# A change to a kernel

A Trainium2 kernel in raw Bass. Each change is traced through the code before it is run; then its result is given, and at the end why.

## The inputs

From the reference program:

~~~python
kernel_name = 'mk_conv_attn_hybrid_d2_conv_nchw256_r4_1123e7'
~~~

The reference program's inputs, by name, type and shape:

~~~text
x: float32 [4, 64, 16, 16]
L0_conv_g: float32 [64]
L0_conv_w_qkv: float32 [384, 64]
L0_conv_w_out: float32 [64, 128]
L0_conv_b_out: float32 [64]
L1_attn_W_qkv: float32 [64, 192]
L1_attn_b_qkv: float32 [192]
L1_attn_W_out: float32 [64, 64]
L1_attn_b_out: float32 [64]
L1_ffn_Wg: float32 [64, 8]
L1_ffn_bg: float32 [8]
L1_ffn_W1: float32 [8, 64, 256]
L1_ffn_b1: float32 [8, 256]
L1_ffn_W2: float32 [8, 256, 64]
L1_ffn_b2: float32 [8, 64]
~~~

## The kernel

This version passes the check below.

~~~python
from contextlib import ExitStack
import concourse.bass as bass
from concourse import mybir
F32 = mybir.dt.float32
F32R = mybir.dt.float32r
BF16 = mybir.dt.bfloat16
U32 = mybir.dt.uint32
ALU = mybir.AluOpType
ACT = mybir.ActivationFunctionType
AX = mybir.AxisListType
P = 128
MASKED = -1e30
PLAN = (
    ("square", 0, (0, 1, 3, 13), ()),
    ("var", 0, (2, 4, 7, 20), ((0,), (1,), (2,), (5,))),
    ("ln", 0, (5, 8, 17, 26), ()),
    ("r", 0, (6, 11, 19, 28), ()),
    ("r2", 0, (10, 15, 24, 30), ()),
    ("xr", 0, (9, 14, 23, 31), ()),
    ("xn", 0, (12, 18, 27, 39), ()),
    ("project", 0, (16, 29, 35, 46), ((3, 4), (4, 3), (2, 0), (6, 7))),
    ("q", 0, (21, 33, 37, 48), ()),
    ("k", 0, (22, 36, 42, 49), ()),
    ("scores", 0, (25, 40, 50, 53), ((0, 6), (6, 2), (4, 2), (6, 0))),
    ("max0", 0, (32, 44, 52, 57), ()),
    ("max1", 0, (34, 45, 54, 61), ()),
    ("turn", 0, (38, 56, 60, 66), ((4,), (5,), (5,), (0,))),
    ("shift", 0, (41, 59, 64, 72), ()),
    ("again", 0, (43, 63, 70, 81), ((4, 0), (6, 2), (6, 4), (4, 6))),
    ("exp0", 0, (47, 67, 74, 88), ()),
    ("exp1", 0, (51, 69, 78, 92), ()),
    ("den", 0, (55, 75, 85, 98), ((4,), (3,), (0,), (6,))),
    ("num", 0, (58, 77, 91, 106), ()),
    ("inv", 0, (62, 80, 95, 111), ()),
    ("weigh", 0, (65, 83, 100, 115), ()),
    ("out", 0, (68, 89, 104, 118), ((1,), (1,), (7,), (1,))),
    ("resid", 0, (71, 93, 107, 122), ()),
    ("center", 1, (73, 96, 110, 124), ((2,), (1,), (0,), (4,))),
    ("square", 1, (76, 99, 114, 127), ()),
    ("var", 1, (79, 102, 116, 130), ()),
    ("ln", 1, (82, 103, 119, 133), ()),
    ("r", 1, (84, 105, 121, 135), ()),
    ("r2", 1, (86, 108, 128, 137), ()),
    ("xr", 1, (87, 109, 123, 138), ()),
    ("xn", 1, (90, 112, 132, 139), ()),
    ("project", 1, (94, 120, 140, 143), ((4, 5), (6, 7), (1, 0), (5, 4))),
    ("q", 1, (101, 125, 142, 145), ()),
    ("k", 1, (97, 129, 144, 148), ()),
    ("scores", 1, (113, 134, 147, 157), ((4, 2), (6, 2), (6, 0), (2, 0))),
    ("max0", 1, (117, 141, 150, 160), ()),
    ("max1", 1, (126, 146, 151, 161), ()),
    ("turn", 1, (131, 152, 155, 164), ((1,), (6,), (7,), (3,))),
    ("shift", 1, (136, 154, 158, 168), ()),
    ("again", 1, (149, 159, 167, 174), ((2, 4), (6, 4), (6, 0), (4, 6))),
    ("exp0", 1, (153, 163, 172, 179), ()),
    ("exp1", 1, (156, 165, 173, 181), ()),
    ("num", 1, (162, 170, 180, 184), ((2,), (3,), (0,), (3,))),
    ("den", 1, (166, 175, 183, 189), ()),
    ("inv", 1, (169, 176, 186, 193), ()),
    ("weigh", 1, (171, 178, 190, 197), ()),
    ("out", 1, (177, 182, 195, 203), ((2,), (1,), (6,), (0,))),
    ("resid", 1, (185, 187, 202, 207), ()),
    ("center", 2, (188, 191, 206, 211), ((2,), (1,), (3,), (6,))),
    ("square", 2, (192, 196, 210, 215), ()),
    ("var", 2, (194, 199, 214, 219), ()),
    ("ln", 2, (198, 201, 216, 225), ()),
    ("r", 2, (200, 205, 220, 227), ()),
    ("r2", 2, (208, 213, 223, 228), ()),
    ("xr", 2, (204, 209, 224, 229), ()),
    ("xn", 2, (212, 217, 226, 232), ()),
    ("gate", 2, (218, 222, 230, 234), ((7,), (2,), (7,), (2,))),
    ("logits", 2, (221, 231, 233, 235), ()),
)
def hybrid_block(nc, x, g0, wqkv0, wout0, bout0, wqkv1, bqkv1, wout1, bout1, wg, bg, w1, b1, w2, b2, out):
    B, C, HH, WW = x.shape
    T = HH * WW
    H = 4
    D0 = wqkv0.shape[0] // 3 // H
    D1 = wqkv1.shape[1] // 3 // H
    E, _, F = w1.shape
    KT = T // P
    FT = F // P
    NK = E * FT
    TT = B * T // P
    TH = TT // 2
    HALF = B * T // 2
    assert (B, C, T, H, D0, D1, E, F) == (4, 64, 256, 4, 32, 16, 8, 256)
    SCALE = (float(D0) ** -0.5, float(D1) ** -0.5)
    EPS = (1e-12, 1e-5, 1e-5)
    GN_EPS = 1e-5
    L1 = T + P
    ROW = (0, D1)
    ORDER = [(step, l, b, banks[b] if banks else ()) for _, step, l, b, banks in
             sorted((place[b], step, l, b, banks) for step, l, place, banks in PLAN for b in range(B))]
    seat, nth, follows = {}, {}, {}
    holder, kinds = [None] * 8, {}
    def take(key, first, n=1):
        kind = key[0:2]
        seat[key] = first
        nth[key] = kinds.get(kind, 0)
        kinds[kind] = nth[key] + 1
        follows[key] = sorted({k for k in holder[first:first + n] if k is not None}, key=str)
        for i in range(first, first + n):
            holder[i] = key
    take(("prep_g", 0), 0)
    take(("prep_t", 0), 2, 2)
    for step, l, b, banks in ORDER:
        if step in ("center", "var") and banks:
            take(("norm", l, b), banks[0])
        elif step == "project":
            take(("yq", l, b), banks[0])
            take(("yk", l, b), banks[1])
        elif step in ("scores", "again"):
            for p in range(2):
                take(("s" if step == "scores" else "t", l, b, p), banks[p], 2)
        elif step == "turn":
            take(("turn", l, b), banks[0])
        elif step in ("den", "num") and banks:
            take(("pv", l, b), banks[0])
        elif step == "out":
            take(("o", l, b), banks[0])
        elif step == "gate":
            take(("logits", l, b), banks[0])
    for k in range(NK):
        take(("h", 0, k), 2 * (k % 3), 2)
    take(("gate_t", 0), 7)
    for e in range(E):
        take(("y", 0, e), 6 + e % 2)
    with ExitStack() as ctx:
        def sb(name, shape, dt=F32):
            return ctx.enter_context(nc.sbuf_tensor(name, shape, dt))
        sems = {}
        def sem(name):
            if name not in sems:
                sems[name] = ctx.enter_context(nc.semaphore(name))
            return sems[name]
        bank = ctx.enter_context(nc.psum_tensor("bank", [P, 8, 512], F32))
        def ps(key, lo=0, hi=512, p0=0, p1=P, i=0):
            return bank[p0:p1, seat[key] + i, lo:hi]
        def two(key, lo=0, hi=512):
            return bank[:, seat[key]:seat[key] + 2, lo:hi]
        def full(key):
            return sem(f"full_{key[0]}{key[1]}")
        def free(key):
            return sem(f"free_{key[0]}{key[1]}")
        def claim(pe, key):
            for k in follows[key]:
                pe.wait_ge(free(k), nth[k] + 1)
        def filled(eng, key):
            eng.wait_ge(full(key), nth[key] + 1)
        def emptied(eng, key):
            eng.wait_ge(free(key), nth[key] + 1)
        X = sb("x", [P, B, T])
        dev = sb("dev", [P, B, T])
        sq = sb("sq", [P, B, T])
        rs2 = sb("rs2", [P, B, T])
        xr = sb("xr", [P, B, T])
        XN = sb("xn", [P, B, T])
        Q = sb("q", [P, B, L1])
        Q2 = sb("q2", [P, B, T])
        K = sb("k", [P, B, L1])
        V1 = sb("v1", [P, B, KT, H, 32])
        mx = [sb(f"mx{l}", [P, B, KT, H, 32]) for l in range(2)]
        mrow = sb("mrow", [P, B, T], F32R)
        pr = sb("pr", [P, B, H, KT * T])
        den = sb("den", [P, B, T])
        rden = sb("rden", [P, B, T])
        dr = sb("dr", [P, B, T])
        att = sb("att", [P, B, T])
        ident = sb("ident", [P, P])
        identb = sb("identb", [P, P], BF16)
        cmask = sb("cmask", [P, 2, P], BF16)
        still = sb("still", [P, 512], BF16)
        onesf = sb("onesf", [P, 32])
        onesr = sb("onesr", [P, P], F32R)
        avg = sb("avg", [P, P])
        centering = sb("centering", [P, P])
        pairs = sb("pairs", [P, P])
        eps = sb("eps", [P, 3])
        iota = sb("iota", [P, E])
        st6 = sb("st6", [P, B, 6])
        mv = sb("mv", [P, B, 2])
        gt = sb("gt", [P, 6, B])
        grow = sb("grow", [P, C])
        wq0 = sb("wq0", [P, 3, C])
        wg0 = sb("wg0", [P, 3, 2, C])
        w0t = sb("w0t", [P, 3, P])
        wo0 = sb("wo0", [P, P])
        wo0t = sb("wo0t", [P, P])
        bcol = sb("bcol", [P, 2])
        w_raw = sb("w_raw", [P, 3 * C])
        wgate = sb("wgate", [P, E])
        w_qk = sb("w_qk", [P, 2, H, 32])
        bqkv = sb("bqkv", [P, 3])
        wo1t = sb("wo1t", [P, 2, C])
        w1_sb = sb("w1_sb", [P, E, F])
        w2_sb = sb("w2_sb", [P, NK, C])
        b1_raw = sb("b1_raw", [NK, P])
        b2_raw = sb("b2_raw", [E, 2, C])
        b1c = sb("b1c", [P, NK])
        b2c = sb("b2c", [P, E])
        bgate = sb("bgate", [P, E])
        lg = sb("lg", [P, TT, E])
        m8 = sb("m8", [P, TT, 8])
        i8 = sb("i8", [P, TT, 8], U32)
        i2 = sb("i2", [P, 2, TT])
        df = sb("df", [P, TT])
        th = sb("th", [P, TT])
        wt = sb("wt", [P, 2, TT])
        eq = sb("eq", [P, 2, TT, E])
        wd = sb("wd", [P, TH, H, 32])
        wT = sb("wT", [P, HALF])
        hid = sb("hid", [P, 4, 2, HALF])
        wc = sb("wc", [P, 2, HALF])
        yw = sb("yw", [P, 2, HALF])
        acc = sb("acc", [P, HALF])
        ld = {n: sem("ld_" + n) for n in ("x", "a", "g", "b", "c", "w1", "w2")}
        stored = sem("stored")
        zeroed = sem("zeroed")
        consts = sem("consts")
        padded = sem("padded")
        still_set = sem("still_set")
        cst = sem("cst")
        stats = sem("stats")
        link = sem("group_chain")
        gact = sem("gact")
        prep_v = sem("prep_v")
        prep_a = sem("prep_a")
        wqk_set = sem("wqk_set")
        vbias = sem("vbias")
        S = {(n, l): sem(f"{n}{l}") for l in range(3) for n in ("dev", "sq", "lnv", "r0", "rs2", "xr", "t2", "xn")}
        S |= {(n, l): sem(f"{n}{l}") for l in range(2) for n in ("shifted", "lden", "rden", "dr", "a", "att")}
        spread1 = sem("spread1")
        gsteps = sem("gsteps")
        tops = sem("tops")
        tanh = sem("tanh")
        shuffled = sem("shuffled")
        hused = sem("hused")
        summed = sem("summed")
        result = sem("result")
        block = ctx.enter_context(nc.Block())
        xo = x.rearrange("b c h w -> c b (h w)")
        oo = out.rearrange("b c h w -> c b (h w)")
        @block.sync
        def _(sp):
            sp.dma_start(X[0:C, :, :], xo).then_inc(ld["x"], 16)
            sp.dma_start(wo0[0:C, :], wout0).then_inc(ld["g"], 16)
            sp.dma_start(wo0[C:P, :], wout0).then_inc(ld["g"], 16)
            sp.dma_start(b1_raw[:, :], b1.rearrange("e (j p) -> (e j) p", p=P)).then_inc(ld["g"], 16)
            for r in range(2):
                sp.dma_start(b2_raw[:, r, :], b2).then_inc(ld["g"], 16)
            for p0 in (0, C):
                sp.dma_start(w_raw[p0:p0 + C, :], wqkv1).then_inc(ld["c"], 16)
            for l, b_ in ((0, bout0), (1, bout1)):
                for p0 in (0, C):
                    sp.dma_start(bcol[p0:p0 + C, l:l + 1], b_.rearrange("(c o) -> c o", o=1)).then_inc(ld["b"], 16)
            sp.wait_ge(zeroed, 4)
            sp.dma_start(wgate[0:C, :], wg).then_inc(ld["c"], 16)
            sp.dma_start(bgate[:, :], bg.partition_broadcast(P)).then_inc(ld["c"], 16)
            bh = bqkv1.rearrange("(s h d o) -> h s d o", s=3, h=H, o=1)
            for h in range(H):
                for s in range(3):
                    sp.dma_start(bqkv[32 * h:32 * h + D1, s:s + 1], bh[h, s]).then_inc(ld["b"], 16)
            for h in range(H):
                for r in range(2):
                    sp.dma_start(wo1t[32 * h:32 * h + D1, r, :], wout1[D1 * h:D1 * h + D1, :]).then_inc(ld["b"], 16)
            for p0 in (0, C):
                sp.dma_start(w1_sb[p0:p0 + C, :, :], w1.rearrange("e c f -> c e f")).then_inc(ld["w1"], 16)
            sp.dma_start(w2_sb[:, :, :], w2.rearrange("e (j p) c -> p (e j) c", p=P)).then_inc(ld["w2"], 16)
            sp.wait_ge(result, 1)
            sp.dma_start(oo[:, 0:2, :], acc[0:C, :].rearrange("p (b t) -> p b t", b=2)).then_inc(stored, 16)
            sp.wait_ge(stored, 32)
        LD_B = 16 * (4 + 3 * H + 2 * H)
        @block.gpsimd
        def _(pool):
            nc.gpsimd.memset(ident[:, :], 0.0).then_inc(consts, 1)
            nc.gpsimd.memset(pairs[:, :], 0.5).then_inc(consts, 1)
            nc.gpsimd.memset(cmask[:, :, :], 0.0).then_inc(consts, 1)
            pool.wait_ge(consts, 3)
            nc.gpsimd.affine_select(out=ident[:, :], in_=ident[:, :], compare_op=ALU.not_equal, fill=1.0,
                                    base=0, pattern=[[-1, P]], channel_multiplier=1).then_inc(consts, 1)
            pv = pairs[:, :].rearrange("p (g r) -> p g r", r=2)
            nc.gpsimd.affine_select(out=pv, in_=pv, compare_op=ALU.is_ge, fill=0.0, base=0,
                                    pattern=[[-2, C], [0, 2]], channel_multiplier=1).then_inc(consts, 1)
            pool.wait_ge(consts, 5)
            nc.gpsimd.affine_select(out=pv, in_=pv, compare_op=ALU.is_ge, fill=0.0, base=1,
                                    pattern=[[2, C], [0, 2]], channel_multiplier=-1).then_inc(consts, 1)
            nc.gpsimd.memset(wgate[:, :], 0.0).then_inc(zeroed, 1)
            nc.gpsimd.memset(bqkv[:, 0:3:2], 0.0).then_inc(zeroed, 1)
            nc.gpsimd.memset(bqkv[:, 1:2], 1.0).then_inc(zeroed, 1)
            nc.gpsimd.memset(wo1t[:, :, :], 0.0).then_inc(zeroed, 1)
            nc.gpsimd.memset(mx[0][:, :, :, :, :], 0.0).then_inc(padded, 1)
            nc.gpsimd.affine_select(out=cmask[:, 0, :], in_=cmask[:, 0, :], compare_op=ALU.is_ge, fill=MASKED,
                                    base=0, pattern=[[-1, P]], channel_multiplier=1).then_inc(consts, 1)
            nc.gpsimd.affine_select(out=cmask[:, 1, :], in_=cmask[:, 1, :], compare_op=ALU.is_ge, fill=MASKED,
                                    base=0, pattern=[[1, P]], channel_multiplier=-1).then_inc(consts, 1)
            nc.gpsimd.memset(mx[1][:, :, :, :, :], 0.0).then_inc(padded, 1)
            nc.gpsimd.memset(w_qk[:, :, :, :], 0.0).then_inc(consts, 1)
            nc.gpsimd.iota(iota[:, :], pattern=[[1, E]], base=0, channel_multiplier=0,
                           allow_small_or_imprecise_dtypes=True).then_inc(consts, 1)
            def xr_(l, b):
                if l == 0:
                    pool.wait_ge(S["r0", l], b + 1)
                    nc.gpsimd.tensor_tensor(xr[:, b, :], dev[:, b, :], sq[:, b, :], ALU.mult).then_inc(S["xr", l], 1)
            for step, l, b, _ in ORDER:
                if step == "xr":
                    xr_(l, b)
                if (step, l, b) == ("xr", 0, 1):
                    nc.gpsimd.memset(V1[:, :, :, :, :], 1.0).then_inc(padded, 1)
                    pool.wait_ge(ld["c"], 16 * 4)
                    pool.wait_ge(consts, 9)
                    nc.gpsimd.tensor_copy(w_qk[:, :, :, 0:D1],
                                          w_raw[:, 0:2 * C].rearrange("p (s h d) -> p s h d", s=2, h=H)).then_inc(wqk_set, 1)
                    nc.gpsimd.memset(wd[:, :, :, :], 0.0).then_inc(padded, 1)
            for e in range(E):
                emptied(pool, ("y", 0, e))
                if e == 0:
                    nc.gpsimd.tensor_tensor(acc[0:C, :], yw[0:C, 0, :], X[0:C, 0:2, :].rearrange("p b t -> p (b t)"), ALU.add).then_inc(summed, 1)
                    pool.wait_ge(summed, 1)
                    nc.gpsimd.tensor_tensor(acc[C:P, :], yw[C:P, 0, :], X[C:P, 2:4, :].rearrange("p b t -> p (b t)"), ALU.add).then_inc(summed, 1)
                elif e < E - 1:
                    pool.wait_ge(summed, e + 1)
                    nc.gpsimd.tensor_tensor(acc[:, :], acc[:, :], yw[:, e % 2, :], ALU.add).then_inc(summed, 1)
        @block.scalar
        def _(act):
            act.dma_start(X[C:P, :, :], xo).then_inc(ld["x"], 16)
            act.dma_start(wq0[:, :, :], wqkv0.rearrange("(t p) c -> p t c", p=P)).then_inc(ld["a"], 16)
            act.dma_start(grow[:, :], g0.partition_broadcast(P)).then_inc(ld["a"], 16)
            nc.scalar.preload_act_table_set("natural_log_exp_and_others")
            act.wait_ge(stats, 4)
            nc.scalar.activation(gt[:, 3, :], gt[:, 2, :], ACT.Ln).then_inc(gact, 1)
            act.wait_ge(gact, 1)
            nc.scalar.activation(gt[:, 3, :], gt[:, 3, :], ACT.Exp, scale=-0.5).then_inc(gact, 1)
            def prep_transposed():
                key = ("prep_t", 0)
                filled(act, key)
                nc.scalar.activation(w0t[:, :, :], ps(key, 0, 3 * P).rearrange("p (t o) -> p t o", t=3),
                                     ACT.Copy, scale=-0.5).then_inc(prep_a, 1)
                nc.scalar.activation(wo0t[:, :], ps(key, 0, P, i=1), ACT.Copy).then_inc(prep_a, 1)
                nc.scalar.activation(b1c[:, :], ps(key, P, P + NK, i=1), ACT.Copy).then_inc(prep_a, 1)
                nc.scalar.activation(b2c[:, :], ps(key, 2 * P, 2 * P + E, i=1), ACT.Copy).then_inc(free(key), 1)
            def square(l, b):
                act.wait_ge(S["dev", l], b + 1)
                centred = ps(("norm", l, b), 0, T) if l else dev[:, b, :]
                nc.scalar.activation(sq[:, b, :], centred, ACT.Square).then_inc(S["sq", l], 1)
            def ln(l, b):
                key = ("norm", l, b)
                filled(act, key)
                nc.scalar.activation(sq[:, b, :], ps(key, T, 2 * T), ACT.Ln, bias=eps[:, l:l + 1]).then_inc(S["lnv", l], 1)
            def r(l, b):
                act.wait_ge(S["lnv", l], b + 1)
                nc.scalar.activation(sq[:, b, :], sq[:, b, :], ACT.Exp, scale=-0.5).then_inc(S["r0", l], 1)
            def r2(l, b):
                act.wait_ge(S["r0", l], b + 1)
                nc.scalar.activation(rs2[:, b, :], sq[:, b, :], ACT.Square).then_inc(S["rs2", l], 1)
            def q(l, b):
                key = ("yq", l, b)
                filled(act, key)
                if l == 0:
                    nc.scalar.activation(Q[:, b, :], ps(key, 0, L1), ACT.Copy).then_inc(free(key), 1)
                else:
                    act.wait_ge(padded, 3)
                    nc.scalar.activation(V1[:, b, 0, :, 0:D1], ps(key, T, T + C).rearrange("p (h d) -> p h d", h=H), ACT.Copy)
                    if b == 0:
                        act.wait_ge(ld["b"], LD_B)
                    nc.scalar.activation(Q[:, b, 0:T], ps(key, 0, T), ACT.Identity, bias=bqkv[:, 0:1]).then_inc(free(key), 1)
            def shift(l, b):
                key = ("turn", l, b)
                if l == 0:
                    filled(act, key)
                    nc.scalar.activation(mrow[:, b, :], ps(key, 0, T), ACT.Copy, scale=-1.0).then_inc(free(key), 1)
            def exp(l, b, p):
                n = (512, L1)[l]
                key = ("t", l, b, p)
                filled(act, key)
                nc.scalar.activation(pr[:, b, 2 * p:2 * p + 2, 0:n], two(key, 0, n), ACT.Exp,
                                     scale=SCALE[l]).then_inc(free(key), 1)
            def inv(l, b):
                if l == 0:
                    filled(act, ("pv", l, b))
                    sums = ps(("pv", l, b), T, 2 * T)
                else:
                    act.wait_ge(spread1, b + 1)
                    sums = den[:, b, :]
                nc.scalar.activation(rden[:, b, :], sums, ACT.Ln).then_inc(S["lden", l], 1)
                act.wait_ge(S["lden", l], b + 1)
                nc.scalar.activation(rden[:, b, :], rden[:, b, :], ACT.Exp, scale=-1.0).then_inc(S["rden", l], 1)
            for step, l, b, _ in ORDER:
                if step == "square":
                    square(l, b)
                elif step == "ln":
                    ln(l, b)
                elif step == "r":
                    r(l, b)
                elif step == "r2":
                    r2(l, b)
                elif step == "q":
                    q(l, b)
                elif step == "shift":
                    shift(l, b)
                elif step in ("exp0", "exp1"):
                    exp(l, b, int(step[3]))
                elif step == "inv":
                    inv(l, b)
                if (step, l, b) == ("square", 0, 0):
                    prep_transposed()
            def gelus(k):
                filled(act, ("h", 0, k))
                if k >= 4:
                    e, j = divmod(k - 4, FT)
                    if j == FT - 1:
                        filled(act, ("y", 0, e))
                    else:
                        act.wait_ge(hused, e + 1)
                nc.scalar.activation(hid[:, k % 4, :, :], two(("h", 0, k)), ACT.Gelu,
                                     bias=b1c[:, k:k + 1]).then_inc(free(("h", 0, k)), 1)
            for k in range(NK):
                gelus(k)
                if k == 0:
                    act.wait_ge(gsteps, 1)
                    nc.scalar.activation(th[:, :], df[:, :], ACT.Tanh, scale=0.5).then_inc(tanh, 1)
            act.wait_ge(result, 1)
            act.dma_start(oo[:, 2:4, :], acc[C:P, :].rearrange("p (b t) -> p b t", b=2)).then_inc(stored, 16)
            act.wait_ge(stored, 32)
        @block.vector
        def _(dve):
            nc.vector.memset(still[:, :], 0.0).then_inc(still_set, 1)
            nc.vector.memset(onesf[:, :], 1.0)
            nc.vector.memset(avg[:, :], 1.0 / P)
            nc.vector.memset(centering[:, :], 1.0)
            for l in range(3):
                i = nc.vector.memset(eps[:, l:l + 1], EPS[l])
            i.then_inc(cst, 1)
            dve.wait_ge(cst, 1)
            nc.vector.tensor_copy(onesr[:, :], centering[:, :]).then_inc(cst, 1)
            dve.wait_ge(consts, 4)
            nc.vector.tensor_copy(identb[:, :], ident[:, :]).then_inc(cst, 1)
            dve.wait_ge(cst, 2)
            nc.vector.tensor_tensor(centering[:, :], ident[:, :], avg[:, :], ALU.subtract).then_inc(cst, 1)
            dve.wait_ge(ld["x"], 32)
            for b in range(B):
                i = nc.vector.bn_stats(st6[:, b, :], X[:, b, :])
            i.then_inc(stats, 1)
            dve.wait_ge(stats, 1)
            for b in range(B):
                i = nc.vector.bn_aggr(mv[:, b, :], st6[:, b, :])
            i.then_inc(stats, 1)
            dve.wait_ge(ld["a"], 32)
            for t in range(3):
                for r in range(2):
                    i = nc.vector.tensor_tensor(wg0[:, t, r, :], wq0[:, t, :], grow[:, :], ALU.mult)
            i.then_inc(prep_v, 1)
            filled(dve, ("prep_g", 0))
            gmv = ps(("prep_g", 0), 0, 2 * B).rearrange("p (b s) -> p b s", s=2)
            nc.vector.tensor_tensor(gt[:, 0, :], mv[:, :, 0], gmv[:, :, 0], ALU.subtract).then_inc(stats, 1)
            dve.wait_ge(stats, 3)
            nc.vector.tensor_tensor(gt[:, 1, :], gt[:, 0, :], gt[:, 0, :], ALU.mult).then_inc(link, 1)
            dve.wait_ge(link, 1)
            nc.vector.scalar_tensor_tensor(gt[:, 2, :], gt[:, 1, :], GN_EPS, gmv[:, :, 1], ALU.add, ALU.add).then_inc(stats, 1)
            dve.wait_ge(gact, 2)
            nc.vector.tensor_tensor(gt[:, 4, :], gt[:, 3, :], gt[:, 3, :], ALU.mult).then_inc(link, 1)
            dve.wait_ge(link, 2)
            nc.vector.tensor_tensor(gt[:, 5, :], gt[:, 4, :], gt[:, 2, :], ALU.mult).then_inc(link, 1)
            dve.wait_ge(link, 3)
            nc.vector.tensor_scalar(gt[:, 4, :], gt[:, 5, :], -0.5, 1.5, ALU.mult, ALU.add).then_inc(link, 1)
            dve.wait_ge(link, 4)
            nc.vector.tensor_tensor(gt[:, 0, :], gt[:, 3, :], gt[:, 4, :], ALU.mult).then_inc(link, 1)
            dve.wait_ge(link, 5)
            nc.vector.scalar_tensor_tensor(gt[:, 1, :], gmv[:, :, 0], -1.0, gt[:, 0, :], ALU.mult, ALU.mult).then_inc(free(("prep_g", 0)), 1)
            emptied(dve, ("prep_g", 0))
            for b in range(B):
                nc.vector.tensor_scalar(dev[:, b, :], X[:, b, :], gt[:, 0, b:b + 1], gt[:, 1, b:b + 1],
                                        ALU.mult, ALU.add).then_inc(S["dev", 0], 1)
            def xr_(l, b):
                key = ("norm", l, b)
                dve.wait_ge(S["r0", l], b + 1)
                nc.vector.scalar_tensor_tensor(xr[:, b, :], ps(key, 0, T), -0.5, sq[:, b, :],
                                               ALU.mult, ALU.mult).then_inc(S["xr", l], 1)
            def xn(l, b):
                key = ("norm", l, b)
                dve.wait_ge(S["rs2", l], b + 1)
                nc.vector.scalar_tensor_tensor(rs2[:, b, :], ps(key, T, 2 * T), EPS[l], rs2[:, b, :],
                                               ALU.add, ALU.mult).then_inc(free(key), 1)
                emptied(dve, key)
                dve.wait_ge(S["xr", l], b + 1)
                nc.vector.scalar_tensor_tensor(XN[:, b, :], rs2[:, b, :], -3.0, xr[:, b, :], ALU.add, ALU.mult).then_inc(S["xn", l], 1)
            def k(l, b):
                key = ("yk", l, b)
                filled(dve, key)
                if l == 0:
                    nc.vector.tensor_copy(K[:, b, :], ps(key, 0, L1)).then_inc(free(key), 1)
                else:
                    dve.wait_ge(padded, 3)
                    nc.vector.tensor_copy(V1[:, b, 1, :, 0:D1], ps(key, T, T + C).rearrange("p (h d) -> p h d", h=H))
                    if b == 0:
                        dve.wait_ge(ld["b"], LD_B)
                    nc.vector.tensor_scalar(K[:, b, 0:T], ps(key, 0, T), bqkv[:, 1:2], None, ALU.add).then_inc(free(key), 1)
            def maxima(l, b, p):
                key = ("s", l, b, p)
                filled(dve, key)
                if b == 0 and p == 0:
                    dve.wait_ge(padded, l + 1)
                top = mx[l][:, b, :, 2 * p:2 * p + 2, ROW[l]]
                if l == 0:
                    i = nc.vector.tensor_reduce(top.rearrange("p q h -> p h q"),
                                                two(key).rearrange("p h (q t) -> p h q t", q=KT), AX.X, ALU.max)
                else:
                    nc.vector.tensor_reduce(top[:, 0, :], two(key, 0, P), AX.X, ALU.max)
                    i = nc.vector.tensor_reduce(top[:, 1, :], two(key, P, L1), AX.X, ALU.max)
                i.then_inc(free(key), 1)
            def shift(l, b):
                key = ("turn", l, b)
                if l:
                    filled(dve, key)
                    nc.vector.tensor_tensor(Q2[:, b, :], Q[:, b, 0:T], ps(key, 0, T), ALU.subtract).then_inc(free(key), 1)
            def sums(l, b):
                key = ("pv", l, b)
                if l:
                    filled(dve, key)
                    nc.vector.stream_shuffle(den[:, b, :], ps(key, 0, T), [D1] * 32).then_inc(spread1, 1)
            def weigh(l, b):
                key = ("pv", l, b)
                dve.wait_ge(S["rden", l], b + 1)
                whole = den[:, b, :] if l else ps(key, T, 2 * T)
                nc.vector.tensor_tensor(dr[:, b, :], whole, rden[:, b, :], ALU.mult).then_inc(S["dr", l], 1)
                nc.vector.tensor_tensor(att[:, b, :], ps(key, 0, T), rden[:, b, :], ALU.mult).then_inc(free(key), 1)
                dve.wait_ge(S["dr", l], b + 1)
                emptied(dve, key)
                nc.vector.scalar_tensor_tensor(att[:, b, :], dr[:, b, :], 2.0, att[:, b, :], ALU.subtract,
                                               ALU.mult).then_inc(S["att", l], 1)
            def resid(l, b):
                key = ("o", l, b)
                filled(dve, key)
                if b == 0:
                    dve.wait_ge(ld["b"], LD_B)
                if (l, b) == (1, 0):
                    nc.vector.tensor_tensor(bcol[:, 1:2], bcol[:, 1:2], ps(key, T, T + 1), ALU.add).then_inc(vbias, 1)
                    dve.wait_ge(vbias, 1)
                nc.vector.scalar_tensor_tensor(X[:, b, :], X[:, b, :], bcol[:, l:l + 1], ps(key, 0, T),
                                               ALU.add, ALU.subtract).then_inc(free(key), 1)
            def logits(l, b):
                key = ("logits", l, b)
                tiles = slice(KT * b, KT * b + KT)
                filled(dve, key)
                nc.vector.tensor_tensor(lg[:, tiles, :], ps(key, 0, KT * E).rearrange("p (t e) -> p t e", e=E),
                                        bgate[:, :].rearrange("p (o e) -> p o e", o=1).to_broadcast([P, KT, E]),
                                        ALU.add).then_inc(free(key), 1)
                emptied(dve, key)
                for t in range(KT * b, KT * b + KT):
                    i = nc.vector.max(m8[:, t, :], lg[:, t, :])
                i.then_inc(tops, 1)
            for step, l, b, _ in ORDER:
                if step == "xr" and l:
                    xr_(l, b)
                elif step == "xn":
                    xn(l, b)
                elif step == "k":
                    k(l, b)
                elif step in ("max0", "max1"):
                    maxima(l, b, int(step[3]))
                elif step == "shift":
                    shift(l, b)
                elif step == "den":
                    sums(l, b)
                elif step == "weigh":
                    weigh(l, b)
                elif step == "resid":
                    resid(l, b)
                elif step == "logits":
                    logits(l, b)
            dve.wait_ge(tops, B)
            nc.vector.tensor_tensor(df[:, :], m8[:, :, 0], m8[:, :, 1], ALU.subtract).then_inc(gsteps, 1)
            for t in range(TT):
                i = nc.vector.max_index(i8[:, t, :], m8[:, t, :], lg[:, t, :])
            i.then_inc(gsteps, 1)
            dve.wait_ge(gsteps, 2)
            for s in range(2):
                i = nc.vector.tensor_copy(i2[:, s, :], i8[:, :, s])
            i.then_inc(gsteps, 1)
            dve.wait_ge(gsteps, 3)
            for s in range(2):
                i = nc.vector.tensor_tensor(eq[:, s, :, :], iota[:, :].rearrange("p (o e) -> p o e", o=1).to_broadcast([P, TT, E]),
                                            i2[:, s, :].rearrange("p (t o) -> p t o", o=1).to_broadcast([P, TT, E]), ALU.is_equal)
            i.then_inc(gsteps, 1)
            dve.wait_ge(tanh, 1)
            nc.vector.tensor_scalar(wt[:, 0, :], th[:, :], 0.5, 0.5, ALU.mult, ALU.add)
            nc.vector.tensor_scalar(wt[:, 1, :], th[:, :], -0.5, 0.5, ALU.mult, ALU.add).then_inc(gsteps, 1)
            dve.wait_ge(gsteps, 5)
            for s in range(2):
                i = nc.vector.tensor_tensor(eq[:, s, :, :], eq[:, s, :, :],
                                            wt[:, s, :].rearrange("p (t o) -> p t o", o=1).to_broadcast([P, TT, E]), ALU.mult)
            i.then_inc(gsteps, 1)
            dve.wait_ge(gsteps, 6)
            dve.wait_ge(padded, 4)
            for a in range(2):
                first, second = (eq[:, s, TH * a:TH * a + TH, :].rearrange("p j (o e) -> p j o e", o=1).to_broadcast([P, TH, 2, E])
                                 for s in range(2))
                i = nc.vector.tensor_tensor(wd[:, :, 2 * a:2 * a + 2, 0:E], first, second, ALU.add)
            i.then_inc(gsteps, 1)
            filled(dve, ("gate_t", 0))
            nc.vector.tensor_copy(wT[:, :], ps(("gate_t", 0))).then_inc(free(("gate_t", 0)), 1)
            emptied(dve, ("gate_t", 0))
            def spread(e):
                nc.vector.stream_shuffle(wc[:, e % 2, :], wT[:, :], [e] * 32).then_inc(shuffled, 1)
            spread(0)
            spread(1)
            for e in range(E):
                key = ("y", 0, e)
                filled(dve, key)
                dve.wait_ge(shuffled, e + 1)
                if e >= 2:
                    dve.wait_ge(summed, e)
                nc.vector.scalar_tensor_tensor(yw[:, e % 2, :], ps(key), b2c[:, e:e + 1], wc[:, e % 2, :],
                                               ALU.add, ALU.mult).then_inc(free(key), 1)
                if e + 2 < E:
                    emptied(dve, key)
                    spread(e + 2)
            dve.wait_ge(summed, E)
            emptied(dve, ("y", 0, E - 1))
            nc.vector.tensor_tensor(acc[:, :], acc[:, :], yw[:, (E - 1) % 2, :], ALU.add).then_inc(result, 1)
        @block.tensor
        def _(pe):
            mm = nc.tensor.matmul
            def idle(key, times, lo=0):
                for _ in range(times):
                    mm(ps(key, lo), still[:, 0:P], still[:, lo:512], start=True, stop=True)
            pe.wait_ge(still_set, 1)
            idle(("prep_g", 0), 15)
            pe.wait_ge(consts, 6)
            pe.wait_ge(stats, 2)
            mm(ps(("prep_g", 0), 0, 2 * B), pairs[:, :], mv[:, :, :].rearrange("p b s -> p (b s)"), start=True, stop=True).then_inc(full(("prep_g", 0)), 1)
            key = ("prep_t", 0)
            pe.wait_ge(prep_v, 1)
            for t in range(3):
                nc.tensor.transpose(ps(key, P * t, P * t + P), wg0[:, t, :, :].rearrange("p r c -> p (r c)"), ident[:, :])
            pe.wait_ge(ld["g"], 16 * 5)
            nc.tensor.transpose(ps(key, 0, P, i=1), wo0[:, :], ident[:, :])
            nc.tensor.transpose(ps(key, P, P + NK, i=1), b1_raw[:, :], ident[0:NK, 0:NK])
            nc.tensor.transpose(ps(key, 2 * P, 2 * P + E, i=1), b2_raw[:, :, :].rearrange("p r c -> p (r c)"),
                                ident[0:E, 0:E]).then_inc(full(key), 1)
            def center(l, b):
                key = ("norm", l, b)
                claim(pe, key)
                if b == 0:
                    pe.wait_ge(cst, 4)
                emptied(pe, ("o", l - 1, b))
                mm(ps(key, 0, T), centering[:, :], X[:, b, :], start=True, stop=True).then_inc(S["dev", l], 1)
            def var(l, b):
                key = ("norm", l, b)
                if l == 0:
                    claim(pe, key)
                    if b == 0:
                        idle(key, 8, T)
                pe.wait_ge(S["sq", l], b + 1)
                mm(ps(key, T, 2 * T), avg[:, :], sq[:, b, :], start=True, stop=True).then_inc(full(key), 1)
            def project(l, b):
                q, k = ("yq", l, b), ("yk", l, b)
                claim(pe, q)
                claim(pe, k)
                if b == 0:
                    if l == 0:
                        idle(q, 8)
                        pe.wait_ge(prep_a, 1)
                    else:
                        pe.wait_ge(wqk_set, 1)
                pe.wait_ge(S["xn", l], b + 1)
                up, low = XN[0:C, b, :], XN[C:P, b, :]
                if l == 0:
                    mm(ps(q, 0, T), w0t[0:C, 0, :], up, start=True, stop=True)
                    mm(ps(k, 0, T), w0t[C:P, 1, :], low, start=True, stop=True)
                    mm(ps(q, T, T + P), up[:, 0:P], w0t[0:C, 2, :], start=True, stop=True).then_inc(full(q), 1)
                    mm(ps(k, T, T + P), low[:, P:T], w0t[C:P, 2, :], start=True, stop=True).then_inc(full(k), 1)
                else:
                    wq, wk = (w_qk[:, s, :, :].rearrange("p h d -> p (h d)") for s in range(2))
                    mm(ps(q, 0, T), wq[0:C, :], up, start=True, stop=True)
                    mm(ps(k, 0, T), wk[C:P, :], low, start=True, stop=True)
                    mm(ps(q, T, T + C), up[:, 0:P], w_raw[0:C, 2 * C:3 * C], start=True, stop=True).then_inc(full(q), 1)
                    mm(ps(k, T, T + C), low[:, P:T], w_raw[C:P, 2 * C:3 * C], start=True, stop=True).then_inc(full(k), 1)
            def blocks(ap):
                return ap.rearrange("p (n c) -> p n c", c=P)[:, 0:3:2, :]
            def twice(ap):
                return ap.rearrange("p (o t) -> p o t", o=1).to_broadcast([ap.shape[0], 2, ap.shape[-1]])
            def bank_of(kind, l, b, h):
                return lambda lo, hi: ps((kind, l, b, h // 2), lo, hi, i=h % 2)
            def rows(h):
                return slice(32 * h, 32 * h + 32)
            def scores(l, b):
                for p in range(2):
                    claim(pe, ("s", l, b, p))
                emptied(pe, ("yq", l, b))
                emptied(pe, ("yk", l, b))
                for q in range(KT):
                    n = T if l == 0 else P * (q + 1)
                    c = (T if l == 0 else P) * q
                    for h in range(H):
                        i = mm(bank_of("s", l, b, h)(c, c + n), Q[rows(h), b, P * q:P * q + P], K[rows(h), b, 0:n],
                               start=(q == 0), stop=True, skip_group_check=True)
                        if l == 0 and q == KT - 1 and h % 2:
                            i.then_inc(full(("s", l)), 1)
                if l:
                    for h in range(H):
                        i = mm(blocks(bank_of("s", l, b, h)(0, L1)), identb[:, :], twice(cmask[:, 0, :]), start=False, stop=True,
                               skip_group_check=True)
                        if h % 2:
                            i.then_inc(full(("s", l)), 1)
            def turn(l, b):
                key = ("turn", l, b)
                claim(pe, key)
                for p in range(2):
                    emptied(pe, ("s", l, b, p))
                for q in range(KT):
                    i = nc.tensor.transpose(ps(key, P * q, P * q + P), mx[l][:, b, q, :, :].rearrange("p h c -> p (h c)"), ident[:, :])
                i.then_inc(full(key), 1)
            def again(l, b):
                for p in range(2):
                    claim(pe, ("t", l, b, p))
                emptied(pe, ("turn", l, b))
                if l == 0:
                    for h in range(H):
                        mm(bank_of("t", l, b, h)(0, 512).rearrange("p (t q) -> p t q", t=KT), onesr[rows(h), :],
                           twice(mrow[rows(h), b, :]), start=True, stop=True, skip_group_check=True)
                for t in range(KT):
                    q0 = P * t if l else 0
                    for h in range(H):
                        i = mm(bank_of("t", l, b, h)(T * t, T * t + T - q0), K[rows(h), b, P * t:P * t + P],
                               (Q2 if l else Q)[rows(h), b, q0:T], start=(l == 1 and t == 0), stop=True, skip_group_check=True)
                        if l == 0 and t == KT - 1 and h % 2:
                            i.then_inc(full(("t", l)), 1)
                if l:
                    for h in range(H):
                        i = mm(blocks(bank_of("t", l, b, h)(0, L1)), identb[:, :], twice(cmask[:, 1, :]), start=False, stop=True,
                               skip_group_check=True)
                        if h % 2:
                            i.then_inc(full(("t", l)), 1)
            def sums(l, b):
                if l == 0:
                    key = ("pv", l, b)
                    claim(pe, key)
                    for p in range(2):
                        emptied(pe, ("t", l, b, p))
                    for t in range(KT):
                        for h in range(H):
                            mm(ps(key, T, 2 * T, 32 * h, 32 * h + 32), onesf[:, :], pr[:, b, h, T * t:T * t + T],
                               start=(t == 0), stop=True, skip_group_check=True)
            def num(l, b):
                key = ("pv", l, b)
                if l:
                    claim(pe, key)
                    for p in range(2):
                        emptied(pe, ("t", l, b, p))
                for t in range(KT):
                    q0 = P * t if l else 0
                    for h in range(H):
                        if l == 0:
                            w = (Q, K)[t][:, b, T + D0 * h:T + D0 * h + D0]
                        else:
                            w = V1[:, b, t, h, :]
                        i = mm(ps(key, q0, T, 32 * h, 32 * h + 32), w, pr[:, b, h, T * t:T * t + T - q0],
                               start=(t == 0), stop=True, skip_group_check=True)
                i.then_inc(full(key), 1)
            def out_(l, b):
                key = ("o", l, b)
                claim(pe, key)
                w = wo0t[:, :] if l == 0 else wo1t[:, :, :].rearrange("p r c -> p (r c)")
                if (l, b) == (0, 0):
                    pe.wait_ge(prep_a, 2)
                if (l, b) == (1, 0):
                    pe.wait_ge(ld["b"], LD_B)
                    mm(ps(key, T, T + 1), w, bqkv[:, 2:3], start=True, stop=True)
                pe.wait_ge(S["att", l], b + 1)
                mm(ps(key, 0, T), w, att[:, b, :], start=True, stop=True).then_inc(full(key), 1)
            def gate(l, b):
                key = ("logits", l, b)
                claim(pe, key)
                idle(key, (2, 2, 4, 4)[b])
                pe.wait_ge(S["xn", l], b + 1)
                for t in range(KT):
                    i = mm(ps(key, E * t, E * t + E), XN[:, b, P * t:P * t + P], wgate[:, :], start=True, stop=True)
                i.then_inc(full(key), 1)
            for step, l, b, _ in ORDER:
                if step == "center":
                    center(l, b)
                elif step == "var":
                    var(l, b)
                elif step == "project":
                    project(l, b)
                elif step == "scores":
                    scores(l, b)
                elif step == "turn":
                    turn(l, b)
                elif step == "again":
                    again(l, b)
                elif step == "den":
                    sums(l, b)
                elif step == "num":
                    num(l, b)
                elif step == "out":
                    out_(l, b)
                elif step == "gate":
                    gate(l, b)
            def up(k):
                key = ("h", 0, k)
                claim(pe, key)
                if k == 0:
                    pe.wait_ge(ld["w1"], 32)
                    pe.wait_ge(S["xn", 2], B)
                e, j = divmod(k, FT)
                for s in range(2):
                    r = slice(C * s, C * s + C)
                    i = mm(ps(key, i=s), w1_sb[r, e, P * j:P * j + P],
                           XN[r, 2 * s:2 * s + 2, :].rearrange("p b t -> p (b t)"), start=True, stop=True)
                i.then_inc(full(key), 1)
            def down(k):
                e, j = divmod(k, FT)
                key = ("y", 0, e)
                if j == 0:
                    claim(pe, key)
                emptied(pe, ("h", 0, k))
                for s in range(2):
                    i = mm(ps(key, p0=C * s, p1=C * s + C), w2_sb[:, k, :], hid[:, k % 4, s, :],
                           start=(j == 0), stop=(j == FT - 1))
                i.then_inc(*((full(key), 1) if j == FT - 1 else (hused, 1)))
            up(0)
            up(1)
            pe.wait_ge(ld["w2"], 16)
            for e in range(E):
                if e + 1 < E:
                    up(FT * e + 2)
                    up(FT * e + 3)
                down(FT * e)
                down(FT * e + 1)
                if e == 0:
                    key = ("gate_t", 0)
                    claim(pe, key)
                    pe.wait_ge(gsteps, 7)
                    for j in range(TH):
                        i = nc.tensor.transpose(ps(key, P * j, P * j + P), wd[:, j, :, :].rearrange("p q c -> p (q c)"), ident[:, :])
                    i.then_inc(full(key), 1)
_INS = ['x', 'L0_conv_g', 'L0_conv_w_qkv', 'L0_conv_w_out', 'L0_conv_b_out', 'L1_attn_W_qkv', 'L1_attn_b_qkv',
        'L1_attn_W_out', 'L1_attn_b_out', 'L1_ffn_Wg', 'L1_ffn_bg', 'L1_ffn_W1', 'L1_ffn_b1', 'L1_ffn_W2', 'L1_ffn_b2']
_OUTS = [((4, 64, 16, 16), 'float32')]
def kernel(**inputs):
    import numpy as _np
    import concourse.bacc as _bacc
    from concourse import mybir as _mybir
    from concourse.bass_utils import run_bass_kernel_spmd as _run
    nc = _bacc.Bacc("TRN2", target_bir_lowering=False, num_devices=1)
    arrays, args = {}, []
    for name in _INS:
        a = _np.ascontiguousarray(inputs[name])
        arrays[f"in_{name}_dram"] = a
        args.append(nc.dram_tensor(f"in_{name}_dram", a.shape, _mybir.dt.from_np(a.dtype), kind="ExternalInput").ap())
    for i, (shape, dtype) in enumerate(_OUTS):
        dt = _mybir.dt.from_np(_np.dtype(dtype))
        args.append(nc.dram_tensor(f"out_{i}_dram", shape, dt, kind="ExternalOutput").ap())
    hybrid_block(nc, *args)
    r = _run(nc, [arrays], core_ids=[0])
    return r.results[0]["out_0_dram"]
~~~

## The check

Each version is built for the chip and then run in the instruction-level simulator with its race detector on. The run must end, and the outputs must be finite and agree with the reference within bounds. A version can fail by a data race, a semaphore race, a deadlock, NaN or inf, wrong values, a read of memory that it has not written, or a refusal by the build. The simulator fills memory that was never written with NaN and refuses most reads of bytes that still belong to an earlier tile. The race detector takes semaphore waits and drains, with what follows from them, as order. Queue order serves between TensorE's matmuls and transposes, except in the row-tile case below; on another engine it does not order a compute instruction's write after an earlier compute instruction's read, whatever the distance. It also counts as data races, when nothing orders them, two engines on one PSUM bank and 32-partition quadrant, reads included; two matmuls from different row tiles of one tiling mode into one bank and quadrant; and two Pool instructions in which different Q7 cores both read or both write the same 16 partitions, the cores being counted from each operand's start partition. A wait on an engine's compute instruction covers its earlier compute instructions. Most reads of SBUF or PSUM bytes last written under another tensor's name are refused, padding included.

## Change 1, to the kernel above

~~~diff
--- before.py
+++ after.py
@@ -273,6 +273,7 @@
         LD_B = 16 * (4 + 3 * H + 2 * H)
         @block.gpsimd
         def _(pool):
+            nc.gpsimd.tensor_tensor(avg[:, :], centering[:, :], ident[:, :], ALU.pow)
             nc.gpsimd.memset(ident[:, :], 0.0).then_inc(consts, 1)
             nc.gpsimd.memset(pairs[:, :], 0.5).then_inc(consts, 1)
             nc.gpsimd.memset(cmask[:, :, :], 0.0).then_inc(consts, 1)
~~~

### Trace

1. The diff has one hunk. It puts `nc.gpsimd.tensor_tensor(avg[:, :], centering[:, :], ident[:, :], ALU.pow)` in front of every other Pool instruction. It reads `centering` and `ident` and writes `avg`, each [128, 128] F32 in SBUF, 512 bytes per partition. It has no wait and no `then_inc`. No PSUM bank, semaphore count or loop changes.

2. Are the operands legal? All three are SBUF tensors of the same shape and dtype starting at partition 0, so the ban on Pool touching PSUM does not apply. Pool runs `tensor_tensor` elsewhere in this kernel with `ALU.mult` and `ALU.add`. Whether `ALU.pow` is accepted there, the Trainium skill does not say. Nothing printed forbids it, so a refusal stays a side possibility.

3. Who writes `ident` before this read? Its writers are `nc.gpsimd.memset(ident[:, :], 0.0).then_inc(consts, 1)` and the first `affine_select` after `pool.wait_ge(consts, 3)`. Both come later on the same Pool queue. No DMA targets `ident`, and neither DVE nor ACT writes it. At the added read all 128 x 128 elements are therefore unwritten on every schedule. `sb("ident", ...)` only reserves the space, so the bytes hold the NaN fill.

4. Who writes `centering` before this read? DVE does, with `nc.vector.memset(centering[:, :], 1.0)`. It is the fourth instruction on the DVE queue, after memsets of `still` (512 elements), `onesf` and `avg`. Pool waits for none of them, and its instruction is the first one on its queue. The read can thus start before DVE has filled `centering`. A second unwritten operand is likely, with no ordering either way.

5. Could the value of `ident` be masked, as with 1 raised to any power? That would need `centering` to be 1.0 already, and it would repair only the result. The access itself would still touch bytes that no instruction has written, which the check names as a failure.

6. Order against DVE on `avg`: DVE runs `nc.vector.memset(avg[:, :], 1.0 / P)`, while Pool writes the same 512 bytes per partition. Neither side waits on the other before those writes. That is a write against a write. Depending on completion, `avg` may end as NaN or as 1/128. It is read by `centering = ident - avg` after `cst` reaches 2, and by the `var` matmuls, so a late Pool write would spread NaN through every norm that uses them.

7. Order on `centering`: Pool reads it while the DVE memset writes it, which is another unordered pair. The later subtraction into `centering` sits behind `dve.wait_ge(consts, 4)`. The increments come from Pool instructions after the added one, and the check says that such a wait covers earlier instructions of the engine. This later pair closes.

8. Order on `ident` within Pool: the added read is followed at once by the memset of `ident`. Queue order on Pool does not order a write after an earlier read for the detector. Both start at partition 0, so core k handles partitions 16k to 16k+15 in each, yet the pair still has no wait. This is one more hazard, met when the memset runs.

9. Do the semaphores still count? `consts` has 3 increments before the first wait, 5 before the next, 6 for the TensorE wait and 9 before the `w_qk` copy: memsets 3, selects 3, mask selects 2, `w_qk` 1, iota 1, ten in all. The added line has no increment, so these counts stay as they were. No deadlock or semaphore race arises.

10. Ranking: the read of `ident` happens in Pool's first instruction, and no schedule can place a writer before it. The races on `avg` and `centering` need the DVE memsets to be issued as well, after those of `still` and `onesf`, so they are met as second accesses. NaN on the way is a consequence of the same unwritten read. The forecast is a failure by a read of never-written memory. A data race report is the nearest alternative, and a refusal of `pow` the lesser one.

Verdict before the run: it reads memory that it has not written, or goes out of bounds (chance of passing: 2 in 100).

### Result

The version failed with a data race.

~~~text
RaceCondition: Single-core race (core 0)
WRITE(avg) without proper synchronization with prior op WRITE(avg) which is Pool instruction #6, but this WRITE is only synchronized with Pool instructions through #4.
Prior Instruction I-95 :  PL TensorTensor out=[dt.float32@avg_set:[[128, 128], [1, 128]]] in=[dt.float32@centering_set:[[128, 128], [1, 128]], dt.float32@ident_set:[[128, 128], [1, 128]]] op=AluOpType.pow 
Current Instruction I-417 : DVE Memset out=[dt.float32@avg_set:[[128, 128], [1, 128]]] mode=Const constant=1006632960 
~~~

## Trying a fix

Step 6 found it: the prior write is I-95, Pool's pow into `avg`; I-417 is DVE's memset, synchronized with Pool only through #4, short of #6. The repair must also cure steps 3, 4, 7 and 8: pow after both inputs, the memset of `avg` after pow.

~~~diff
--- before.py
+++ after.py
@@ -222,4 +222,5 @@
         still_set = sem("still_set")
         cst = sem("cst")
+        powed = sem("powed")
         stats = sem("stats")
         link = sem("group_chain")
@@ -274,5 +275,4 @@
         @block.gpsimd
         def _(pool):
-            nc.gpsimd.tensor_tensor(avg[:, :], centering[:, :], ident[:, :], ALU.pow)
             nc.gpsimd.memset(ident[:, :], 0.0).then_inc(consts, 1)
             nc.gpsimd.memset(pairs[:, :], 0.5).then_inc(consts, 1)
@@ -285,4 +285,6 @@
                                     pattern=[[-2, C], [0, 2]], channel_multiplier=1).then_inc(consts, 1)
             pool.wait_ge(consts, 5)
+            pool.wait_ge(cst, 1)
+            nc.gpsimd.tensor_tensor(avg[:, :], centering[:, :], ident[:, :], ALU.pow).then_inc(powed, 1)
             nc.gpsimd.affine_select(out=pv, in_=pv, compare_op=ALU.is_ge, fill=0.0, base=1,
                                     pattern=[[2, C], [0, 2]], channel_multiplier=-1).then_inc(consts, 1)
@@ -428,5 +430,4 @@
             nc.vector.memset(still[:, :], 0.0).then_inc(still_set, 1)
             nc.vector.memset(onesf[:, :], 1.0)
-            nc.vector.memset(avg[:, :], 1.0 / P)
             nc.vector.memset(centering[:, :], 1.0)
             for l in range(3):
@@ -436,6 +437,8 @@
             nc.vector.tensor_copy(onesr[:, :], centering[:, :]).then_inc(cst, 1)
             dve.wait_ge(consts, 4)
+            dve.wait_ge(powed, 1)
+            nc.vector.memset(avg[:, :], 1.0 / P)
             nc.vector.tensor_copy(identb[:, :], ident[:, :]).then_inc(cst, 1)
-            dve.wait_ge(cst, 2)
+            dve.wait_ge(cst, 3)
             nc.vector.tensor_tensor(centering[:, :], ident[:, :], avg[:, :], ALU.subtract).then_inc(cst, 1)
             dve.wait_ge(ld["x"], 32)
~~~

Pool now reads a finished `ident` and a `centering` of ones. DVE waits for `powed` before it sets `avg` to 1/128 and rewrites `centering`. The wait for `cst` at 3 covers the memset before the subtraction; the total stays 4. DVE's first `cst` increment needs no Pool work, so no cycle forms. `var` follows the memset through `dev` and `sq`. The remaining risk is `pow` on Pool or the extra semaphore, both small. Chance of passing: 91 in 100.

The patched version passed the check.

The run confirms that the patched order passes and that `ALU.pow` is accepted on Pool; the patched version was not run on a chip. The patch cures the fault. It gives up the early memset of `avg`, which now waits for Pool, and the pow's result, all ones, which the memset overwrites unread. No run tested the `cst` hunk alone; the code requires it, because the subtraction reads the `avg` just written.

## Why change 1 failed

The check decides: only waits and drains, with what follows from them, order two engines' writes to the same bytes. Before the change DVE alone wrote `avg`.

A chip could be harmed too. The Trainium skill's architecture overview calls unsynced access to one memory a real hazard. If Pool's write lands last, `avg` no longer holds 1/128 for `centering` and `var`; whether a chip loses that race was not run.

The trace in hindsight. Step 10 went wrong. Step 6 already held the reported pair, but step 10 ranked it below the read of `ident` because that read is in "Pool's first instruction". It assumed that touching never-written bytes is reported first. The printed check fills such memory with NaN and also lists its read as a failure, so the wording left the ranking open. The read is as certain as step 3 says, yet the race was what the run reported. The missing order on `avg` is certain as well, since no wait precedes either write, so that the races "need the DVE memsets to be issued" was no ground for ranking them lower.

The counts in step 9 are right: ten `consts` increments. The further faults of steps 3, 4, 7 and 8 come from the same line in its first place. The message confirms none of them. The patched version removes them by its order: pow follows the last write of `ident` and the memset of `centering`, and the later subtraction into `centering` follows pow. Its pass also settles the doubt in step 2 about `pow`, as far as the check goes.

To carry over. When an instruction without a wait is put first on one engine's queue, look up who else reads or writes its output and who writes its inputs, and whether waits or drains order each such pair. Do not rank a read of NaN-filled, never-written memory above such an unordered pair of writes merely because it is issued earlier.
